# A change to a kernel

A Trainium2 kernel in Tile for eight cores. Each change is traced through the code before it is run; then its result is given, and at the end why.

## The inputs

From the reference program:

~~~python
kernel_name = 'mk_cond_resid_d2_seqx_r4_2562d1'
~~~

The reference program's inputs, by name, type and shape, before any split over the cores:

~~~text
x: bfloat16 [64, 64, 512]
cond_2048: bfloat16 [64, 512]
L0_cond_W_ih: bfloat16 [512, 1536]
L0_cond_W_hh: bfloat16 [512, 1536]
L0_cond_b_ih: bfloat16 [1536]
L0_cond_b_hh: bfloat16 [1536]
L1_cond_ada_w: bfloat16 [512, 3072]
L1_cond_ada_b: bfloat16 [3072]
L1_cond_qkv_w: bfloat16 [512, 6144]
L1_cond_qkv_b: bfloat16 [6144]
L1_cond_out_w: bfloat16 [2048, 512]
L1_cond_out_b: bfloat16 [512]
L1_cond_ffn_w1: bfloat16 [512, 2048]
L1_cond_ffn_b1: bfloat16 [2048]
L1_cond_ffn_w2: bfloat16 [2048, 512]
L1_cond_ffn_b2: bfloat16 [512]
~~~

## The kernel

This version passes the check below.

~~~python
from contextlib import ExitStack
import concourse.bass as bass
import concourse.tile as tile
from concourse import mybir
from concourse.masks import make_identity
F32 = mybir.dt.float32
BF16 = mybir.dt.bfloat16
AF = mybir.ActivationFunctionType
ALU = mybir.AluOpType
AX = mybir.AxisListType
def input_shard_spec():
    ax = ("core_a", "core_b", "hbm")
    return {"x": (ax, None, None), "cond_2048": (ax, None)}
def kernel(tc, ins, outs):
    nc = tc.nc
    P = 128
    x, cond = ins["x"], ins["cond_2048"]
    out = outs[0]
    pe, dve, act, pool_e = nc.tensor, nc.vector, nc.scalar, nc.gpsimd
    act.preload_act_table_set("sigmoid_and_others")
    with ExitStack() as es:
        es.enter_context(tc.block(schedule_with_timeline_sim=True))
        cp = es.enter_context(tc.sbuf_pool(name="const", bufs=1))
        pf = es.enter_context(tc.psum_pool(name="psf", bufs=3))
        qp = es.enter_context(tc.sbuf_pool(name="qk", bufs=1))
        gru_es = ExitStack()
        gp = gru_es.enter_context(tc.sbuf_pool(name="gru", bufs=1))
        sp = gru_es.enter_context(tc.sbuf_pool(name="st", bufs=2))
        wes = ExitStack()
        wp = wes.enter_context(tc.sbuf_pool(name="qkvw", bufs=1, side="right"))
        pp = gru_es.enter_context(tc.psum_pool(name="ps", bufs=1))
        condt = cp.tile([8, 512], BF16, name="condt")
        braw = cp.tile([24, P], BF16, name="braw")
        braw2 = cp.tile([96, P], BF16, name="braw2")
        xt = [gp.tile([P, 512], BF16, name=f"xt{c}") for c in range(4)]
        def xload(c, eng):
            for b in range(8):
                eng.dma_start(out=xt[c][16 * b:16 * b + 16, :], in_=x[b, 16 * c:16 * c + 16, :])
        xload(0, nc.sync)
        nc.scalar.dma_start(out=condt[:], in_=cond[:, :])
        for r0, nm in ((0, "L0_cond_b_ih"), (12, "L0_cond_b_hh")):
            nc.scalar.dma_start(out=braw[r0:r0 + 12, :], in_=ins[nm].rearrange("(a p) -> a p", p=P))
        wih = gp.tile([P, 4, 1536], BF16, name="wih")
        whh = gp.tile([P, 4, 1536], BF16, name="whh")
        def wload(dst, name, eng=nc.sync, cols=None):
            v = ins[name].rearrange("(k p) n -> p k n", p=P)
            for k in range(dst.shape[1]):
                eng.dma_start(out=dst[:, k, :], in_=v[:, k, :] if cols is None else v[:, k, cols])
        wload(wih, "L0_cond_W_ih")
        wload(whh, "L0_cond_W_hh")
        r0 = 0
        for nm, n in (("L1_cond_ada_b", 24), ("L1_cond_qkv_b", 48), ("L1_cond_out_b", 4), ("L1_cond_ffn_b1", 16),
                      ("L1_cond_ffn_b2", 4)):
            nc.sync.dma_start(out=braw2[r0:r0 + n, :], in_=ins[nm].rearrange("(a p) -> a p", p=P))
            r0 += n
        for c in range(1, 4):
            xload(c, nc.sync)
        adaw = [sp.tile([P, 4, 512], BF16, name="adaw") for _ in range(6)]
        for i in range(6):
            wload(adaw[i], "L1_cond_ada_w", cols=slice(i * 512, (i + 1) * 512))
        qkvw = wp.tile([P, 4, 6144], BF16, name="qkvw")
        wload(qkvw, "L1_cond_qkv_w")
        ow = cp.tile([P, 16, 512], BF16, name="ow")
        ow_v = ins["L1_cond_out_w"].rearrange("(k p) n -> p k n", p=P)
        for i in range(4):
            nc.sync.dma_start(out=ow[:, 4 * i:4 * i + 4, :], in_=ow_v[:, 4 * i:4 * i + 4, :])
        ident = cp.tile([P, P], BF16, name="ident")
        make_identity(nc, ident[:])
        ones = cp.tile([P, P], BF16, name="ones")
        pool_e.memset(ones[:], 1.0 / 512)
        onef = cp.tile([P, P], BF16, name="onef")
        pool_e.memset(onef[:], 1.0)
        mhalf = cp.tile([P, 2], F32, name="mhalf")
        pool_e.memset(mhalf[:], -0.5)
        def ftile(shape, dt=F32):
            return pf.tile(shape, dt, name="f")
        xT = cp.tile([P, 4, 8, 64], BF16, name="xT")
        def xtrans(c):
            pt = ftile([P, 4, 8, 16], BF16)
            for k in range(4):
                pe.transpose(pt[:, k].rearrange("p b t -> p (b t)"), xt[c][:, k * P:(k + 1) * P], ident[:])
            (act.copy if c % 2 else dve.tensor_copy)(xT[:, :, :, 16 * c:16 * c + 16], pt[:])
        xtrans(0)
        bias = cp.tile([P, 24], F32, name="bias")
        pt = ftile([P, 24], BF16)
        pe.transpose(pt[:], braw[:], ident[:24, :24])
        dve.tensor_copy(bias[:], pt[:])
        bsum = cp.tile([P, 12], F32, name="bsum")
        dve.tensor_add(bsum[:, 0:8], bias[:, 0:8], bias[:, 12:20])
        dve.tensor_copy(bsum[:, 8:12], bias[:, 8:12])
        H = [sp.tile([P, 2, 8, 2], BF16, name=f"H{i}", bufs=4) for i in range(2)]
        condT = cp.tile([P, 4, 8], BF16, name="condT")
        pt = ftile([P, 4, 8], BF16)
        for k in range(4):
            pe.transpose(pt[:, k], condt[:, k * P:(k + 1) * P], ident[:8, :8])
        for i in range(2):
            dve.tensor_copy(H[i][:, :, :, 1], pt[:, 2 * i:2 * i + 2])
        dve.tensor_copy(condT[:], pt[:])
        GR = [gp.tile([P, 64, 2, 8], BF16, name=f"GR{i}") for i in range(2)]
        GNZ = [gp.tile([P, 64, 48], BF16, name=f"GNZ{i}") for i in range(2)]
        for i in range(2):
            for j in range(2):
                dve.tensor_copy(GNZ[i][:, :, 16 * j:16 * j + 16:2],
                                bias[:, 20 + 2 * i + j:21 + 2 * i + j].unsqueeze(2).to_broadcast([P, 64, 8]))
        def gi(t0, nt):
            ts = slice(t0, t0 + nt)
            for g2 in range(6):
                ps = ftile([P, 2, 8, nt])
                for j in range(2):
                    g = 2 * g2 + j
                    for k in range(4):
                        pe.matmul(ps[:, j], lhsT=wih[:, k, g * P:(g + 1) * P], rhs=xT[:, k, :, ts],
                                  start=(k == 0), stop=(k == 3))
                i = g2 % 2
                if g2 < 2:
                    d = GR[i][:, ts]
                elif g2 < 4:
                    d = GNZ[i][:, ts, 32:48].rearrange("p t (j b) -> p t j b", j=2)
                else:
                    d = GNZ[i][:, ts, 1:32:2].rearrange("p t (j b) -> p t j b", j=2)
                if i == 0:
                    dve.tensor_add(d.rearrange("p t j b -> p j b t"), ps[:],
                                   bsum[:, 2 * g2:2 * g2 + 2].unsqueeze(2).unsqueeze(3).to_broadcast([P, 2, 8, nt]))
                else:
                    for j in range(2):
                        act.activation(d[:, :, j].rearrange("p t b -> p b t"), ps[:, j], AF.Identity,
                                       bias=bsum[:, 2 * g2 + j:2 * g2 + j + 1])
        D0r = [[gp.tile([P, 16, 2], F32, name=f"D0r{i}{h}") for i in range(2)] for h in range(2)]
        D0z = [[gp.tile([P, 16, 2], F32, name=f"D0z{i}{h}") for i in range(2)] for h in range(2)]
        for t_ in D0r[0] + D0z[0] + D0r[1] + D0z[1]:
            pool_e.memset(t_[:], 0.0)
        y = cp.tile([P, 4, 8, 64], BF16, name="y")
        def fl(ap):
            return ap.rearrange("p a b -> p (a b)")
        REP = 4
        def step(t, H):
            hk = [H[k // 2][:, k % 2, :, 1].unsqueeze(1).to_broadcast([P, REP, 8]) for k in range(4)]
            R = [pp.tile([P, REP, 16], F32, name=f"R{i}") for i in range(2)]
            NZ = [pp.tile([P, REP, 48], F32, name=f"NZ{i}") for i in range(2)]
            SS = pp.tile([P, 2, 32], F32, name="SS")
            for i in range(2):
                pe.matmul(R[i][:, 0], lhsT=ident[:], rhs=GR[i][:, t], start=True, stop=False, skip_group_check=True)
                pe.matmul(NZ[i][:, 0], lhsT=ident[:], rhs=GNZ[i][:, t], start=True, stop=False, skip_group_check=True)
            def mm(i, gate, ks):
                for j in range(2):
                    g = gate * 4 + 2 * i + j
                    if gate == 0:
                        o = R[i][:, :, 8 * j:8 * j + 8]
                    elif gate == 2:
                        o = NZ[i][:, 0:REP, 16 * j:16 * j + 16:2]
                    else:
                        o = NZ[i][:, 0:REP, 32 + 8 * j:40 + 8 * j]
                    for k in ks:
                        pe.matmul(o, lhsT=whh[:, k, g * P:(g + 1) * P], rhs=hk[k], start=False, stop=(k == 3),
                                  skip_group_check=True)
            for gate in (0, 2, 1):
                mm(0, gate, (0, 1))
            mm(0, 0, (2, 3))
            mm(0, 2, (2, 3))
            mm(1, 0, (0, 1, 2, 3))
            mm(0, 1, (2, 3))
            mm(1, 2, (0, 1, 2, 3))
            mm(1, 1, (0, 1, 2, 3))
            Hn = []
            for i in range(2):
                dr, dz = D0r[i][t % 2], D0z[i][t % 2]
                S = SS[:, i]
                d1 = sp.tile([P, 16, 2], F32, name=f"d1{i}")
                zt = sp.tile([P, 16], F32, name=f"zt{i}")
                act.activation(dr[:, :, 1], R[i][:, 0], AF.Sigmoid)
                dve.tensor_tensor_scan(S, fl(dr[:]), NZ[i][:, 0, 0:32], 0.0, ALU.mult, ALU.add)
                act.activation(zt[:], NZ[i][:, 0, 32:48], AF.Sigmoid)
                dve.tensor_mul(d1[:, :, 1], zt[:], fl(H[i][:, :, :, 1]))
                act.activation(dz[:, :, 1], NZ[i][:, 0, 32:48], AF.Sigmoid, scale=-1.0)
                act.activation(d1[:, :, 0], SS[:, i, 1:32:2], AF.Tanh)
                h_ = sp.tile([P, 2, 8, 2], BF16, name=f"H{i}", bufs=4)
                dve.tensor_tensor_scan(h_[:].rearrange("p k b c -> p (k b c)"), fl(dz[:]), fl(d1[:]), 0.0, ALU.mult, ALU.add)
                Hn.append(h_)
            for i in range(2):
                pool_e.tensor_add(y[:, 2 * i:2 * i + 2, :, t], xT[:, 2 * i:2 * i + 2, :, t], Hn[i][:, :, :, 1])
            return Hn
        B_ADA, B_QKV, B_OUT, B_F1, B_F2 = 0, 24, 72, 76, 92
        bias2 = cp.tile([P, 96], F32, name="bias2")
        biasb = cp.tile([P, 96], BF16, name="biasb")
        def bias_load():
            pt = ftile([P, 96], BF16)
            pe.transpose(pt[:], braw2[:], ident[:96, :96])
            dve.tensor_copy(bias2[:], pt[:])
            pool_e.tensor_copy(biasb[:], bias2[:])
        ada = cp.tile([P, 24, 8], F32, name="ada")
        def ada_all():
            for i in range(6):
                ps = ftile([P, 4, 8])
                for j in range(4):
                    for k in range(4):
                        pe.matmul(ps[:, j], lhsT=adaw[i][:, k, j * P:(j + 1) * P], rhs=condT[:, k],
                                  start=(k == 0), stop=(k == 3))
                dve.scalar_tensor_tensor(
                    ada[:, 4 * i:4 * i + 4, :], ps[:], 1.0 if i in (1, 4) else 0.0,
                    bias2[:, B_ADA + 4 * i:B_ADA + 4 * i + 4].unsqueeze(2).to_broadcast([P, 4, 8]), ALU.add, ALU.add)
        def layernorm(src, dst, i_sh, b0, nb, nt, pool, fast):
            n = nb * nt
            kw = max(1, 256 // n)
            ps = ftile([P, nb, nt])
            for k in range(4):
                pe.matmul(ps[:], lhsT=ones[:], rhs=src[:, k], start=(k == 0), stop=(k == 3))
            yc = pool.tile([P, 4, nb, nt], BF16, name="yc")
            sq = pool.tile([P, 4, nb, nt], BF16, name="sq")
            eng = dve if fast else pool_e
            for k in range(0, 4, kw):
                kr = slice(k, k + kw)
                dve.tensor_sub(yc[:, kr], src[:, kr], ps[:].unsqueeze(1).to_broadcast([P, kw, nb, nt]))
                eng.tensor_mul(sq[:, kr], yc[:, kr], yc[:, kr])
            yield
            m = (n + P - 1) // P
            p_ = min(n, P)
            ps2 = ftile([p_, m])
            for j in range(m):
                for k in range(4):
                    pe.matmul(ps2[:, j:j + 1], lhsT=sq[:, k].rearrange("p b t -> p (b t)")[:, j * p_:(j + 1) * p_],
                              rhs=ones[:, 0:1], start=(k == 0), stop=(k == 3))
            ve = pool.tile([p_, m], F32, name="ve")
            dve.tensor_scalar(ve[:], ps2[:], 1e-6, None, op0=ALU.add)
            rs = pool.tile([p_, m], F32, name="rs")
            pool_e.tensor_tensor(rs[:], ve[:], mhalf[:p_, 0:m], op=ALU.pow)
            dg = pool.tile([p_, m, p_], BF16, name="dg")
            for j in range(m):
                dve.tensor_scalar(dg[:, j], ident[:p_, :p_], rs[:, j:j + 1], None, op0=ALU.mult)
            yield
            ps3 = ftile([P, nb, nt])
            pf3 = ps3[:].rearrange("p b t -> p (b t)")
            for j in range(m):
                pe.matmul(pf3[:, j * p_:(j + 1) * p_], lhsT=onef[:p_, :], rhs=dg[:, j], start=True, stop=True)
            for k in range(0, 4, kw):
                kr = slice(k, k + kw)
                def mod(i_):
                    return ada[:, 4 * i_ + k:4 * i_ + k + kw, b0:b0 + nb].unsqueeze(3).to_broadcast([P, kw, nb, nt])
                dve.tensor_mul(yc[:, kr], yc[:, kr], ps3[:].unsqueeze(1).to_broadcast([P, kw, nb, nt]))
                e2 = eng if k < 3 else pool_e
                e2.tensor_mul(yc[:, kr], yc[:, kr], mod(i_sh + 1))
                e2.tensor_add(dst[:, kr], yc[:, kr], mod(i_sh))
        x1 = cp.tile([P, 4, 2, 8, 32], BF16, name="x1")
        q = qp.tile([P, 16, 8, 64], BF16, name="q", offset=0)
        kk = qp.tile([P, 16, 8, 64], BF16, name="kk", offset=16384)
        V = [[cp.tile([P, 2048], BF16, name=f"V{u}{g}") for g in range(2)] for u in range(2)]
        def x1ts(t0, nt):
            return x1[:, :, t0 // 32, :, t0 % 32:t0 % 32 + nt]
        def ln1(t0, nt, fast=False):
            for _ in layernorm(y[:, :, :, t0:t0 + nt], x1ts(t0, nt), 0, 0, 8, nt, sp, fast):
                pass
        def qkproj(t0, nt, heads):
            ts = slice(t0, t0 + nt)
            x1v = x1ts(t0, nt)
            hw = 256 // (8 * nt)
            for h0 in heads[::hw]:
                for isk in range(2):
                    ps = ftile([P, hw, 8, nt])
                    for j in range(hw):
                        c = (16 * isk + h0 + j) * P
                        for k in range(4):
                            pe.matmul(ps[:, j], lhsT=qkvw[:, k, c:c + P], rhs=x1v[:, k], start=(k == 0), stop=(k == 3))
                    if isk:
                        act.copy(kk[:, h0:h0 + hw, :, ts], ps[:])
                    else:
                        dve.tensor_add(q[:, h0:h0 + hw, :, ts], ps[:],
                                       bias2[:, B_QKV + h0:B_QKV + h0 + hw].unsqueeze(2).unsqueeze(3)
                                       .to_broadcast([P, hw, 8, nt]))
        def qk(t0, nt):
            ln1(t0, nt)
            qkproj(t0, nt, range(16))
        def vproj(u, g, tail=False):
            w = 512 if tail else 256
            for n in range(2048 // w):
                ps = ftile([P, w])
                for k in range(4):
                    pe.matmul(ps[:], lhsT=x1[:, k, u, 4 * g:4 * g + 4, :].rearrange("p b t -> p (b t)"),
                              rhs=qkvw[:, k, 4096 + n * w:4096 + (n + 1) * w], start=(k == 0), stop=(k == 3))
                (act.copy if tail or n % 2 else dve.tensor_copy)(V[u][g][:, n * w:(n + 1) * w], ps[:])
        gi(0, 16)
        for c in range(4):
            for t in range(16 * c, 16 * c + 16):
                H = step(t, H)
            if c < 3:
                xtrans(c + 1)
                gi(16 * c + 16, 16)
        bias_load()
        ada_all()
        qk(0, 16)
        qk(16, 16)
        vproj(0, 0)
        vproj(0, 1)
        qk(32, 16)
        qk(48, 8)
        obias = cp.tile([P, 4], F32, name="obias")
        pso = ftile([P, 4])
        for d in range(4):
            for h in range(16):
                pe.matmul(pso[:, d:d + 1], lhsT=ow[:, h, d * P:(d + 1) * P], rhs=biasb[:, B_QKV + 32 + h:B_QKV + 33 + h],
                          start=(h == 0), stop=(h == 15))
        dve.tensor_add(obias[:], pso[:], bias2[:, B_OUT:B_OUT + 4])
        ln1(56, 8, True)
        gru_es.close()
        tp = es.enter_context(tc.sbuf_pool(name="tail", bufs=1, reuse_waits="tile"))
        every = [qp.tile([P, 8, 512], BF16, name=f"every{i}", offset=8192 * i) for i in range(4)]
        w1 = tp.tile([P, 4, 2048], BF16, name="w1")
        t2 = es.enter_context(tc.sbuf_pool(name="tail2", bufs=2, reuse_waits="tile"))
        pq = es.enter_context(tc.psum_pool(name="pst", bufs=5, reuse_waits="tile"))
        wload(w1, "L1_cond_ffn_w1")
        def qtile(shape, dt=F32):
            return pq.tile(shape, dt, name="o")
        PT = [tp.tile([P, 8, 2, 128], BF16, name=f"PT{g}") for g in range(2)]
        def softmax(g, hq):
            S = qtile([P, 2, 4, 64])
            for x2 in range(2):
                for b4 in range(4):
                    for h2 in range(2):
                        h = (hq * 2 + x2) * 2 + h2
                        pe.matmul(S[h2 * 64:(h2 + 1) * 64, x2, b4, :], lhsT=q[:, h, 4 * g + b4, :],
                                  rhs=kk[:, h, 4 * g + b4, :], start=True, stop=True)
            Sv = S[:].rearrange("p x b s -> p (x b) s")
            mx = t2.tile([P, 8], F32, name="mx")
            dve.tensor_reduce(mx[:], Sv, AX.X, ALU.max)
            sx = t2.tile([P, 8, 64], F32, name="sx")
            dve.tensor_sub(sx[:], Sv, mx[:].unsqueeze(2).to_broadcast([P, 8, 64]))
            E = t2.tile([P, 8, 64], BF16, name="E", bufs=3)
            act.activation(E[:], sx[:], AF.Exp, scale=128.0 ** -0.5)
            sm = t2.tile([P, 8], F32, name="sm")
            dve.tensor_reduce(sm[:], E[:], AX.X, ALU.add)
            ri = t2.tile([P, 8], F32, name="ri")
            dve.reciprocal(ri[:], sm[:])
            Pn = t2.tile([P, 2, 2, 4, 32], BF16, name="Pn", bufs=3)
            for x2 in range(2):
                pool_e.tensor_mul(Pn[:, x2].rearrange("p u b s -> p b u s"),
                                  E[:, 4 * x2:4 * x2 + 4, :].rearrange("p b (u s) -> p b u s", u=2),
                                  ri[:, 4 * x2:4 * x2 + 4].unsqueeze(2).unsqueeze(3).to_broadcast([P, 4, 2, 32]))
            pt = ftile([P, 2, 2, 128], BF16)
            for x2 in range(2):
                for u in range(2):
                    pe.transpose(pt[:, x2, u], Pn[:, x2, u].rearrange("p b s -> p (b s)"), ident[:])
            act.copy(PT[g][:, 2 * hq:2 * hq + 2], pt[:])
        attnT = [tp.tile([P, 16, 256], BF16, name=f"attnT{g}") for g in range(2)]
        def pv(g):
            for hh in range(2):
                O = [qtile([P, 8, 64]) for _ in range(4)]
                for h8 in range(8):
                    h = hh * 8 + h8
                    for u in range(2):
                        for b4 in range(4):
                            bs = slice(32 * b4, 32 * b4 + 32)
                            pe.matmul(O[b4][:, h8, :], lhsT=V[u][g][bs, h * P:(h + 1) * P],
                                      rhs=PT[g][bs, h // 2, u, (h % 2) * 64:(h % 2) * 64 + 64],
                                      start=(u == 0), stop=(u == 1), tile_position=(32 * b4, 0))
                for b4 in range(4):
                    (act.copy if b4 % 2 else dve.tensor_copy)(
                        attnT[g][:, hh * 8:hh * 8 + 8, b4 * 64:(b4 + 1) * 64], O[b4][:])
        for hq in range(4):
            qkproj(56, 8, range(4 * hq, 4 * hq + 4))
            softmax(0, hq)
        vproj(1, 0, True)
        for hq in range(4):
            softmax(1, hq)
        vproj(1, 1, True)
        wes.close()
        t3 = es.enter_context(tc.sbuf_pool(name="tail3", bufs=1, side="right", reuse_waits="tile"))
        w2 = t3.tile([P, 16, 512], BF16, name="w2")
        mine = [t3.tile([P, 512], BF16, name=f"mine{i}") for i in range(4)]
        w2_v = ins["L1_cond_ffn_w2"].rearrange("(k p) n -> p k n", p=P)
        for i in range(4):
            nc.sync.dma_start(out=w2[:, 4 * i:4 * i + 4, :], in_=w2_v[:, 4 * i:4 * i + 4, :])
        xm = [tp.tile([P, 4, 4, 64], BF16, name=f"xm{g}") for g in range(2)]
        x2 = [tp.tile([P, 4, 4, 64], BF16, name=f"x2{g}") for g in range(2)]
        def gated(dst, ps, bcol, i_, d, b0, nb):
            dve.scalar_tensor_tensor(dst, ps, bcol, ada[:, 4 * i_ + d, b0:b0 + nb].unsqueeze(2).to_broadcast([P, nb, 64]),
                                     ALU.add, ALU.mult)
        def outproj(g):
            for d in range(4):
                ps = ftile([P, 4, 64])
                for h in range(16):
                    pe.matmul(ps[:], lhsT=ow[:, h, d * P:(d + 1) * P], rhs=attnT[g][:, h, :], start=(h == 0), stop=(h == 15))
                tmp = t2.tile([P, 4, 64], F32, name="tmp")
                gated(tmp[:], ps[:], obias[:, d:d + 1], 2, d, 4 * g, 4)
                dve.tensor_add(xm[g][:, d], tmp[:], y[:, d, 4 * g:4 * g + 4, :])
        def ln2(g):
            return layernorm(xm[g][:], x2[g][:], 3, 4 * g, 4, 64, tp, True)
        hT = [None, None]
        def ffn1(g, ms):
            if hT[g] is None:
                hT[g] = t3.tile([P, 16, 256], BF16, name=f"hT{g}")
            for m in ms:
                ps = qtile([P, 256])
                for k in range(4):
                    pe.matmul(ps[:], lhsT=w1[:, k, m * P:(m + 1) * P], rhs=x2[g][:, k].rearrange("p b t -> p (b t)"),
                              start=(k == 0), stop=(k == 3))
                act.activation(hT[g][:, m, :], ps[:], AF.Gelu, bias=bias2[:, B_F1 + m:B_F1 + m + 1])
        ov = out.rearrange("(r i b) t d -> i (b t) r d", r=8, i=4)
        def ffn2(g, j):
            i, b0 = 2 * g + j, 4 * g + 2 * j
            fin = t2.tile([P, 4, 2, 64], BF16, name="fin")
            pt = qtile([P, 4, 128], BF16)
            for d in range(4):
                ps = ftile([P, 2, 64])
                for m in range(16):
                    pe.matmul(ps[:], lhsT=w2[:, m, d * P:(d + 1) * P], rhs=hT[g][:, m, 128 * j:128 * j + 128],
                              start=(m == 0), stop=(m == 15))
                r = t2.tile([P, 2, 64], F32, name="r")
                pool_e.tensor_add(r[:], xm[g][:, d, 2 * j:2 * j + 2], y[:, d, b0:b0 + 2, :])
                tmp = t2.tile([P, 2, 64], F32, name="tmp2")
                gated(tmp[:], ps[:], bias2[:, B_F2 + d:B_F2 + d + 1], 5, d, b0, 2)
                dve.tensor_add(fin[:, d], tmp[:], r[:])
                pe.transpose(pt[:, d], fin[:, d].rearrange("p b t -> p (b t)"), ident[:])
            dve.tensor_copy(mine[i][:], pt[:].rearrange("p d n -> p (d n)"))
            with tc.collective(replica_groups=[list(range(8))], shared_outs=[every[i][:]], sems=1) as cc:
                (recv,) = cc.sems
                cc.remote_dma_broadcast_einops(every[i][:], mine[i][:], remote_sem=recv, repeat="R p f -> S p R f")
                cc.wait_inc(recv, 16, acquire=[every[i][:]])
            nc.sync.dma_start(out=ov[i], in_=every[i][:])
        pv(0)
        outproj(0)
        for _ in ln2(0):
            pass
        pv(1)
        outproj(1)
        n = 0
        for _ in ln2(1):
            ffn1(0, range(n, n + 6))
            n += 6
        ffn1(0, range(n, 16))
        ffn2(0, 0)
        ffn2(0, 1)
        ffn1(1, range(16))
        ffn2(1, 0)
        ffn2(1, 1)
~~~

## The check

Each version is built for the chip and then run in the instruction-level simulator with its race detector on. The run must end, and the outputs must be finite and agree with the reference within bounds. A version can fail by a data race, a semaphore race, a deadlock, NaN or inf, wrong values, a read of memory that it has not written, or a refusal by the build. The simulator fills memory that was never written with NaN and refuses most reads of bytes that still belong to an earlier tile. Tile gives a tile its slot at its first write; tiles of one tag take their slots in the order in which the code first writes them, while other ready work may be reordered; a deadlock over slots is found when the kernel is built. The race detector takes semaphore waits and drains, with what follows from them, as order. Queue order serves between TensorE's matmuls and transposes, except in the row-tile case below; on another engine it does not order a compute instruction's write after an earlier compute instruction's read, whatever the distance. It also counts as data races, when nothing orders them, two engines on one PSUM bank and 32-partition quadrant, reads included; two matmuls from different row tiles of one tiling mode into one bank and quadrant; and two Pool instructions in which different Q7 cores both read or both write the same 16 partitions, the cores being counted from each operand's start partition. A wait on an engine's compute instruction covers its earlier compute instructions. Most reads of SBUF or PSUM bytes last written under another tensor's name are refused, padding included.

## Change 1, to the kernel above

~~~diff
--- before.py
+++ after.py
@@ -21,7 +21,7 @@
     with ExitStack() as es:
         es.enter_context(tc.block(schedule_with_timeline_sim=True))
         cp = es.enter_context(tc.sbuf_pool(name="const", bufs=1))
-        pf = es.enter_context(tc.psum_pool(name="psf", bufs=3))
+        pf = es.enter_context(tc.psum_pool(name="psf", bufs=2))
         qp = es.enter_context(tc.sbuf_pool(name="qk", bufs=1))
         gru_es = ExitStack()
         gp = gru_es.enter_context(tc.sbuf_pool(name="gru", bufs=1))
@@ -34,12 +34,11 @@
         braw2 = cp.tile([96, P], BF16, name="braw2")
         xt = [gp.tile([P, 512], BF16, name=f"xt{c}") for c in range(4)]
         def xload(c, eng):
-            for b in range(8):
-                eng.dma_start(out=xt[c][16 * b:16 * b + 16, :], in_=x[b, 16 * c:16 * c + 16, :])
-        xload(0, nc.sync)
-        nc.scalar.dma_start(out=condt[:], in_=cond[:, :])
+            eng.dma_start(out=xt[c][:].rearrange("(b t) d -> b t d", b=8), in_=x[:, 16 * c:16 * c + 16, :])
+        xload(0, nc.scalar)
         for r0, nm in ((0, "L0_cond_b_ih"), (12, "L0_cond_b_hh")):
             nc.scalar.dma_start(out=braw[r0:r0 + 12, :], in_=ins[nm].rearrange("(a p) -> a p", p=P))
+        nc.gpsimd.dma_start(out=condt[:], in_=cond[:, :])
         wih = gp.tile([P, 4, 1536], BF16, name="wih")
         whh = gp.tile([P, 4, 1536], BF16, name="whh")
         def wload(dst, name, eng=nc.sync, cols=None):
@@ -48,18 +47,26 @@
                 eng.dma_start(out=dst[:, k, :], in_=v[:, k, :] if cols is None else v[:, k, cols])
         wload(wih, "L0_cond_W_ih")
         wload(whh, "L0_cond_W_hh")
+        xload(1, nc.sync)
+        adaw = [sp.tile([P, 4, 512], BF16, name="adaw") for _ in range(6)]
+        for i in range(2):
+            wload(adaw[i], "L1_cond_ada_w", cols=slice(i * 512, (i + 1) * 512))
         r0 = 0
         for nm, n in (("L1_cond_ada_b", 24), ("L1_cond_qkv_b", 48), ("L1_cond_out_b", 4), ("L1_cond_ffn_b1", 16),
                       ("L1_cond_ffn_b2", 4)):
             nc.sync.dma_start(out=braw2[r0:r0 + n, :], in_=ins[nm].rearrange("(a p) -> a p", p=P))
             r0 += n
-        for c in range(1, 4):
-            xload(c, nc.sync)
-        adaw = [sp.tile([P, 4, 512], BF16, name="adaw") for _ in range(6)]
-        for i in range(6):
+        qkvw = wp.tile([P, 4, 6144], BF16, name="qkvw")
+        qkv_v = ins["L1_cond_qkv_w"].rearrange("(k p) n -> p k n", p=P)
+        def qkvload(c0, n):
+            for k in range(4):
+                nc.sync.dma_start(out=qkvw[:, k, c0:c0 + n], in_=qkv_v[:, k, c0:c0 + n])
+        xload(2, nc.sync)
+        qkvload(0, 4096)
+        xload(3, nc.sync)
+        qkvload(4096, 2048)
+        for i in range(2, 6):
             wload(adaw[i], "L1_cond_ada_w", cols=slice(i * 512, (i + 1) * 512))
-        qkvw = wp.tile([P, 4, 6144], BF16, name="qkvw")
-        wload(qkvw, "L1_cond_qkv_w")
         ow = cp.tile([P, 16, 512], BF16, name="ow")
         ow_v = ins["L1_cond_out_w"].rearrange("(k p) n -> p k n", p=P)
         for i in range(4):
@@ -97,11 +104,12 @@
             dve.tensor_copy(H[i][:, :, :, 1], pt[:, 2 * i:2 * i + 2])
         dve.tensor_copy(condT[:], pt[:])
         GR = [gp.tile([P, 64, 2, 8], BF16, name=f"GR{i}") for i in range(2)]
-        GNZ = [gp.tile([P, 64, 48], BF16, name=f"GNZ{i}") for i in range(2)]
+        GN = [gp.tile([P, 64, 32], BF16, name=f"GN{i}") for i in range(2)]
+        GZ = [gp.tile([P, 64, 2, 8], BF16, name=f"GZ{i}") for i in range(2)]
         for i in range(2):
             for j in range(2):
-                dve.tensor_copy(GNZ[i][:, :, 16 * j:16 * j + 16:2],
-                                bias[:, 20 + 2 * i + j:21 + 2 * i + j].unsqueeze(2).to_broadcast([P, 64, 8]))
+                pool_e.tensor_copy(GN[i][:, :, 16 * j:16 * j + 16:2],
+                                   bias[:, 20 + 2 * i + j:21 + 2 * i + j].unsqueeze(2).to_broadcast([P, 64, 8]))
         def gi(t0, nt):
             ts = slice(t0, t0 + nt)
             for g2 in range(6):
@@ -115,9 +123,9 @@
                 if g2 < 2:
                     d = GR[i][:, ts]
                 elif g2 < 4:
-                    d = GNZ[i][:, ts, 32:48].rearrange("p t (j b) -> p t j b", j=2)
+                    d = GZ[i][:, ts]
                 else:
-                    d = GNZ[i][:, ts, 1:32:2].rearrange("p t (j b) -> p t j b", j=2)
+                    d = GN[i][:, ts, 1:32:2].rearrange("p t (j b) -> p t j b", j=2)
                 if i == 0:
                     dve.tensor_add(d.rearrange("p t j b -> p j b t"), ps[:],
                                    bsum[:, 2 * g2:2 * g2 + 2].unsqueeze(2).unsqueeze(3).to_broadcast([P, 2, 8, nt]))
@@ -136,20 +144,20 @@
         def step(t, H):
             hk = [H[k // 2][:, k % 2, :, 1].unsqueeze(1).to_broadcast([P, REP, 8]) for k in range(4)]
             R = [pp.tile([P, REP, 16], F32, name=f"R{i}") for i in range(2)]
-            NZ = [pp.tile([P, REP, 48], F32, name=f"NZ{i}") for i in range(2)]
-            SS = pp.tile([P, 2, 32], F32, name="SS")
+            N = [pp.tile([P, REP, 32], F32, name=f"N{i}") for i in range(2)]
+            Z = [pp.tile([P, REP, 16], F32, name=f"Z{i}") for i in range(2)]
             for i in range(2):
-                pe.matmul(R[i][:, 0], lhsT=ident[:], rhs=GR[i][:, t], start=True, stop=False, skip_group_check=True)
-                pe.matmul(NZ[i][:, 0], lhsT=ident[:], rhs=GNZ[i][:, t], start=True, stop=False, skip_group_check=True)
+                for d, s_ in ((R, GR), (N, GN), (Z, GZ)):
+                    pe.matmul(d[i][:, 0], lhsT=ident[:], rhs=s_[i][:, t], start=True, stop=False, skip_group_check=True)
             def mm(i, gate, ks):
                 for j in range(2):
                     g = gate * 4 + 2 * i + j
                     if gate == 0:
                         o = R[i][:, :, 8 * j:8 * j + 8]
                     elif gate == 2:
-                        o = NZ[i][:, 0:REP, 16 * j:16 * j + 16:2]
+                        o = N[i][:, :, 16 * j:16 * j + 16:2]
                     else:
-                        o = NZ[i][:, 0:REP, 32 + 8 * j:40 + 8 * j]
+                        o = Z[i][:, :, 8 * j:8 * j + 8]
                     for k in ks:
                         pe.matmul(o, lhsT=whh[:, k, g * P:(g + 1) * P], rhs=hk[k], start=False, stop=(k == 3),
                                   skip_group_check=True)
@@ -164,15 +172,15 @@
             Hn = []
             for i in range(2):
                 dr, dz = D0r[i][t % 2], D0z[i][t % 2]
-                S = SS[:, i]
+                S = sp.tile([P, 32], F32, name=f"S{i}")
                 d1 = sp.tile([P, 16, 2], F32, name=f"d1{i}")
                 zt = sp.tile([P, 16], F32, name=f"zt{i}")
                 act.activation(dr[:, :, 1], R[i][:, 0], AF.Sigmoid)
-                dve.tensor_tensor_scan(S, fl(dr[:]), NZ[i][:, 0, 0:32], 0.0, ALU.mult, ALU.add)
-                act.activation(zt[:], NZ[i][:, 0, 32:48], AF.Sigmoid)
+                dve.tensor_tensor_scan(S[:], fl(dr[:]), N[i][:, 0], 0.0, ALU.mult, ALU.add)
+                act.activation(zt[:], Z[i][:, 0], AF.Sigmoid)
                 dve.tensor_mul(d1[:, :, 1], zt[:], fl(H[i][:, :, :, 1]))
-                act.activation(dz[:, :, 1], NZ[i][:, 0, 32:48], AF.Sigmoid, scale=-1.0)
-                act.activation(d1[:, :, 0], SS[:, i, 1:32:2], AF.Tanh)
+                act.activation(dz[:, :, 1], Z[i][:, 0], AF.Sigmoid, scale=-1.0)
+                act.activation(d1[:, :, 0], S[:, 1:32:2], AF.Tanh)
                 h_ = sp.tile([P, 2, 8, 2], BF16, name=f"H{i}", bufs=4)
                 dve.tensor_tensor_scan(h_[:].rearrange("p k b c -> p (k b c)"), fl(dz[:]), fl(d1[:]), 0.0, ALU.mult, ALU.add)
                 Hn.append(h_)
@@ -198,7 +206,7 @@
                 dve.scalar_tensor_tensor(
                     ada[:, 4 * i:4 * i + 4, :], ps[:], 1.0 if i in (1, 4) else 0.0,
                     bias2[:, B_ADA + 4 * i:B_ADA + 4 * i + 4].unsqueeze(2).to_broadcast([P, 4, 8]), ALU.add, ALU.add)
-        def layernorm(src, dst, i_sh, b0, nb, nt, pool, fast):
+        def layernorm(src, dst, i_sh, b0, nb, nt, pool, fast, ftile=ftile):
             n = nb * nt
             kw = max(1, 256 // n)
             ps = ftile([P, nb, nt])
@@ -268,9 +276,9 @@
         def qk(t0, nt):
             ln1(t0, nt)
             qkproj(t0, nt, range(16))
-        def vproj(u, g, tail=False):
+        def vproj(u, g, tail=False, ns=None):
             w = 512 if tail else 256
-            for n in range(2048 // w):
+            for n in ns or range(2048 // w):
                 ps = ftile([P, w])
                 for k in range(4):
                     pe.matmul(ps[:], lhsT=x1[:, k, u, 4 * g:4 * g + 4, :].rearrange("p b t -> p (b t)"),
@@ -301,14 +309,20 @@
         ln1(56, 8, True)
         gru_es.close()
         tp = es.enter_context(tc.sbuf_pool(name="tail", bufs=1, reuse_waits="tile"))
-        every = [qp.tile([P, 8, 512], BF16, name=f"every{i}", offset=8192 * i) for i in range(4)]
+        every = {b: qp.tile([64 if b > 5 else P, 8, 512], BF16, name=f"every{b}", offset=8192 * i)
+                 for i, b in enumerate((0, 2, 4, 6, 7))}
         w1 = tp.tile([P, 4, 2048], BF16, name="w1")
         t2 = es.enter_context(tc.sbuf_pool(name="tail2", bufs=2, reuse_waits="tile"))
-        pq = es.enter_context(tc.psum_pool(name="pst", bufs=5, reuse_waits="tile"))
+        pq = es.enter_context(tc.psum_pool(name="pst", bufs=1, reuse_waits="tile"))
         wload(w1, "L1_cond_ffn_w1")
         def qtile(shape, dt=F32):
-            return pq.tile(shape, dt, name="o")
+            return pq.tile(shape, dt, name="o", bufs=4)
+        def ttile(shape, dt=BF16):
+            return pq.tile(shape, dt, name="t")
+        def ltile(shape, dt=F32):
+            return pq.tile(shape, dt, name="l")
         PT = [tp.tile([P, 8, 2, 128], BF16, name=f"PT{g}") for g in range(2)]
+        Pns = {}
         def softmax(g, hq):
             S = qtile([P, 2, 4, 64])
             for x2 in range(2):
@@ -328,19 +342,21 @@
             dve.tensor_reduce(sm[:], E[:], AX.X, ALU.add)
             ri = t2.tile([P, 8], F32, name="ri")
             dve.reciprocal(ri[:], sm[:])
-            Pn = t2.tile([P, 2, 2, 4, 32], BF16, name="Pn", bufs=3)
+            Pn = Pns[g, hq] = t2.tile([P, 2, 2, 4, 32], BF16, name="Pn", bufs=4)
             for x2 in range(2):
                 pool_e.tensor_mul(Pn[:, x2].rearrange("p u b s -> p b u s"),
                                   E[:, 4 * x2:4 * x2 + 4, :].rearrange("p b (u s) -> p b u s", u=2),
                                   ri[:, 4 * x2:4 * x2 + 4].unsqueeze(2).unsqueeze(3).to_broadcast([P, 4, 2, 32]))
-            pt = ftile([P, 2, 2, 128], BF16)
+        def probsT(g, hq):
+            Pn = Pns.pop((g, hq))
+            pt = ttile([P, 2, 2, 128])
             for x2 in range(2):
                 for u in range(2):
                     pe.transpose(pt[:, x2, u], Pn[:, x2, u].rearrange("p b s -> p (b s)"), ident[:])
             act.copy(PT[g][:, 2 * hq:2 * hq + 2], pt[:])
         attnT = [tp.tile([P, 16, 256], BF16, name=f"attnT{g}") for g in range(2)]
-        def pv(g):
-            for hh in range(2):
+        def pv(g, hhs=(0, 1)):
+            for hh in hhs:
                 O = [qtile([P, 8, 64]) for _ in range(4)]
                 for h8 in range(8):
                     h = hh * 8 + h8
@@ -353,17 +369,23 @@
                 for b4 in range(4):
                     (act.copy if b4 % 2 else dve.tensor_copy)(
                         attnT[g][:, hh * 8:hh * 8 + 8, b4 * 64:(b4 + 1) * 64], O[b4][:])
-        for hq in range(4):
-            qkproj(56, 8, range(4 * hq, 4 * hq + 4))
-            softmax(0, hq)
-        vproj(1, 0, True)
-        for hq in range(4):
-            softmax(1, hq)
-        vproj(1, 1, True)
+        seq = [(g, hq) for g in range(2) for hq in range(4)]
+        for i, (g, hq) in enumerate(seq):
+            if g == 0:
+                qkproj(56, 8, range(4 * hq, 4 * hq + 4))
+            softmax(g, hq)
+            if i >= 2:
+                probsT(*seq[i - 2])
+            if i >= 4:
+                vproj(1, i // 2 - 2, True, (2 * (i % 2), 2 * (i % 2) + 1))
+            if i == 5:
+                pv(0, (0,))
+        probsT(1, 2)
+        pv(0, (1,))
+        probsT(1, 3)
         wes.close()
         t3 = es.enter_context(tc.sbuf_pool(name="tail3", bufs=1, side="right", reuse_waits="tile"))
         w2 = t3.tile([P, 16, 512], BF16, name="w2")
-        mine = [t3.tile([P, 512], BF16, name=f"mine{i}") for i in range(4)]
         w2_v = ins["L1_cond_ffn_w2"].rearrange("(k p) n -> p k n", p=P)
         for i in range(4):
             nc.sync.dma_start(out=w2[:, 4 * i:4 * i + 4, :], in_=w2_v[:, 4 * i:4 * i + 4, :])
@@ -381,52 +403,73 @@
                 gated(tmp[:], ps[:], obias[:, d:d + 1], 2, d, 4 * g, 4)
                 dve.tensor_add(xm[g][:, d], tmp[:], y[:, d, 4 * g:4 * g + 4, :])
         def ln2(g):
-            return layernorm(xm[g][:], x2[g][:], 3, 4 * g, 4, 64, tp, True)
-        hT = [None, None]
-        def ffn1(g, ms):
-            if hT[g] is None:
-                hT[g] = t3.tile([P, 16, 256], BF16, name=f"hT{g}")
-            for m in ms:
-                ps = qtile([P, 256])
-                for k in range(4):
-                    pe.matmul(ps[:], lhsT=w1[:, k, m * P:(m + 1) * P], rhs=x2[g][:, k].rearrange("p b t -> p (b t)"),
-                              start=(k == 0), stop=(k == 3))
-                act.activation(hT[g][:, m, :], ps[:], AF.Gelu, bias=bias2[:, B_F1 + m:B_F1 + m + 1])
-        ov = out.rearrange("(r i b) t d -> i (b t) r d", r=8, i=4)
-        def ffn2(g, j):
-            i, b0 = 2 * g + j, 4 * g + 2 * j
-            fin = t2.tile([P, 4, 2, 64], BF16, name="fin")
-            pt = qtile([P, 4, 128], BF16)
+            return layernorm(xm[g][:], x2[g][:], 3, 4 * g, 4, 64, tp, True, ltile)
+        hTs = {}
+        def ffn1(b0, nb, ms=range(16)):
+            g, n = b0 // 4, nb * 64
+            if b0 not in hTs:
+                hTs[b0] = t3.tile([P, 16, n], BF16, name=f"hT{b0}")
+            hT = hTs[b0]
+            mg = 8 if nb == 1 else 1
+            xs = x2[g][:, :, b0 % 4:b0 % 4 + nb, :].rearrange("p k b t -> p k (b t)")
+            for m0 in ms[::mg]:
+                ps = qtile([P, mg, n])
+                if mg > 1:
+                    pe.matmul(ps[:], lhsT=ident[:], rhs=biasb[:, B_F1 + m0:B_F1 + m0 + mg].unsqueeze(2).to_broadcast([P, mg, n]),
+                              start=True, stop=False, skip_group_check=True)
+                for j in range(mg):
+                    m = m0 + j
+                    for k in range(4):
+                        pe.matmul(ps[:, j], lhsT=w1[:, k, m * P:(m + 1) * P], rhs=xs[:, k],
+                                  start=(mg == 1 and k == 0), stop=(k == 3), skip_group_check=mg > 1)
+                if mg > 1:
+                    act.activation(hT[:, m0:m0 + mg, :], ps[:], AF.Gelu)
+                else:
+                    act.activation(hT[:, m0, :], ps[:, 0], AF.Gelu, bias=bias2[:, B_F1 + m0:B_F1 + m0 + 1])
+        def ffn2(bh, b0, nb):
+            g, n = b0 // 4, nb * 64
+            hT = hTs[bh]
+            c0 = (b0 - bh) * 64
+            fin = t2.tile([P, 4, nb, 64], BF16, name="fin")
+            pt = ttile([n, 4, 128])
             for d in range(4):
-                ps = ftile([P, 2, 64])
+                ps = ftile([P, nb, 64])
                 for m in range(16):
-                    pe.matmul(ps[:], lhsT=w2[:, m, d * P:(d + 1) * P], rhs=hT[g][:, m, 128 * j:128 * j + 128],
+                    pe.matmul(ps[:], lhsT=w2[:, m, d * P:(d + 1) * P], rhs=hT[:, m, c0:c0 + n],
                               start=(m == 0), stop=(m == 15))
-                r = t2.tile([P, 2, 64], F32, name="r")
-                pool_e.tensor_add(r[:], xm[g][:, d, 2 * j:2 * j + 2], y[:, d, b0:b0 + 2, :])
-                tmp = t2.tile([P, 2, 64], F32, name="tmp2")
-                gated(tmp[:], ps[:], bias2[:, B_F2 + d:B_F2 + d + 1], 5, d, b0, 2)
+                r = t2.tile([P, nb, 64], F32, name="r")
+                pool_e.tensor_add(r[:], xm[g][:, d, b0 % 4:b0 % 4 + nb], y[:, d, b0:b0 + nb, :])
+                tmp = t2.tile([P, nb, 64], F32, name="tmp2")
+                gated(tmp[:], ps[:], bias2[:, B_F2 + d:B_F2 + d + 1], 5, d, b0, nb)
                 dve.tensor_add(fin[:, d], tmp[:], r[:])
                 pe.transpose(pt[:, d], fin[:, d].rearrange("p b t -> p (b t)"), ident[:])
-            dve.tensor_copy(mine[i][:], pt[:].rearrange("p d n -> p (d n)"))
-            with tc.collective(replica_groups=[list(range(8))], shared_outs=[every[i][:]], sems=1) as cc:
+            mine = t3.tile([n, 512], BF16, name=f"mine{b0}")
+            dve.tensor_copy(mine[:], pt[:].rearrange("p d n -> p (d n)"))
+            ev = every[b0]
+            with tc.collective(replica_groups=[list(range(8))], shared_outs=[ev[:]], sems=1) as cc:
                 (recv,) = cc.sems
-                cc.remote_dma_broadcast_einops(every[i][:], mine[i][:], remote_sem=recv, repeat="R p f -> S p R f")
-                cc.wait_inc(recv, 16, acquire=[every[i][:]])
-            nc.sync.dma_start(out=ov[i], in_=every[i][:])
-        pv(0)
+                cc.remote_dma_broadcast_einops(ev[:], mine[:], remote_sem=recv, repeat="R p f -> S p R f")
+                cc.wait_inc(recv, 16, acquire=[ev[:]])
+            ov = out.rearrange("(r b) t d -> r (b t) d", r=8)[:, b0 * 64:b0 * 64 + n, :]
+            nc.sync.dma_start(out=ov.rearrange("r n d -> n r d"), in_=ev[:])
         outproj(0)
-        for _ in ln2(0):
-            pass
-        pv(1)
+        l0 = ln2(0)
+        pv(1, (0,))
+        next(l0)
+        pv(1, (1,))
+        next(l0)
         outproj(1)
-        n = 0
-        for _ in ln2(1):
-            ffn1(0, range(n, n + 6))
-            n += 6
-        ffn1(0, range(n, 16))
-        ffn2(0, 0)
-        ffn2(0, 1)
-        ffn1(1, range(16))
-        ffn2(1, 0)
-        ffn2(1, 1)
+        next(l0, None)
+        l1 = ln2(1)
+        ffn1(0, 4, range(0, 4))
+        next(l1)
+        ffn1(0, 4, range(4, 8))
+        next(l1)
+        ffn1(0, 4, range(8, 12))
+        next(l1, None)
+        ffn1(0, 4, range(12, 16))
+        ffn2(0, 0, 2)
+        ffn2(0, 2, 2)
+        for b0, nb in ((4, 2), (6, 1), (7, 1)):
+            ffn1(b0, nb)
+            ffn2(b0, b0, nb)
~~~

### Trace

1. The hunks in order.
- `psf` goes from 3 to 2 bufs.
- `xload` becomes one DMA through `rearrange("(b t) d -> b t d", b=8)`. `xload(0)` moves to the ACT queue and `condt` to the Pool queue.
- The sync loads are reordered: adaw 0-1, braw2, qkvw in two column parts, then adaw 2-5.
- `GNZ` splits into `GN`/`GZ`, with `GN`'s even columns filled by Pool. `NZ` splits into PSUM `N`/`Z`. `SS` becomes an SBUF tile `S{i}`.
- `layernorm` takes an `ftile` argument and `vproj` takes `ns`.
- `every` becomes five tiles at offsets 0..32768, two of them with 64 partitions. `pst` becomes tags o (4), t (1), l (1). `Pn` has 4 bufs.
- `probsT` is split out of `softmax`, and the attention loop is pipelined.
- `mine`, `hT`, `ffn1` and `ffn2` are keyed by batch. The output view and the final order change.

2. PSUM banks. The GRU phase has psf 2 + R0,R1,N0,N1,Z0,Z1 = 8. The tail has psf 2 + o 4 + t 1 + l 1 = 8. The largest new tiles are `qtile([P, 8, 64])`, 2048 B, and `ttile([n,4,128])` in bf16, 1024 B. Every tile fits one bank.

3. `xload`. The destination dims are b (16 partitions, count 8), t (1 partition, count 16) and d (1, 512). The Trainium skill's DMA page warns that an SBUF-side pattern whose non-leading dim steps whole partitions mis-addresses. Is t such a dim? As written, yes. However, 16 rows × 8 and 1 row × 16 are in order and gapless, so they describe the same set as one partition dim of 128. The page's example, `(k p) f -> p k f`, is permuted and cannot fold that way. Whether the builder folds the split is not in the printed lines. Element order is right: partition 16b+t receives x[b,16c+t], as in the eight old DMAs. This stays open as a risk.

4. Load order. `adaw` has 2 slots, so adaw[2] waits for `ada_all` i=0 to finish reading adaw[0]. That needs condT (Pool queue), bias2 (braw2, issued before adaw[2]) and ident. xloads 1 to 3 and both qkvw parts precede adaw[2] on sync. Only adaw 3-5, `ow` and later loads stand behind it, and `ow` is first read in `pso`, after `ada_all`. There is no cycle. The qkvw column parts 0..4095 and 4096..6143 cover 6144. The braw2 rows are 24+48+4+16+4 = 96.

5. GRU step. `GN` even columns come from `pool_e.tensor_copy` (SBUF to SBUF, legal) and odd columns from `gi`. `GZ` is fully written by g2=2,3. In each bank the identity matmul with start=True on row 0 clears the bits of the whole bank. The recurrent matmuls with start=False then add in row 0, and in rows 1..3 overwrite on k=0 and add afterwards. N odd columns in row 0 keep the gi value; rows 1..3 are never read. The order for i=0 is R0, N0, Z0, each finished in its own bank, so no start hits another group. At t=0 the one slot of each tag is unused; at t=31 and at t=63 it is freed by ACT or DVE reads of the previous step, which depend only on earlier PE work. No cycle.

6. `S`. The scan takes (0,r) and (hn, gi_n): odd entries become r·hn+gi_n, and tanh reads `S[:, 1:32:2]`. Two bufs suffice. R and Z have only ACT as reader and N only DVE; Tile orders PE's writes against them.

7. `psf` at 2 slots. Does any body hold three live tiles? `layernorm` has ps, ps2 and ps3 one after another, while `qkproj`, `vproj`, `outproj` and `ada_all` hold one each. With tag l at 1 slot, ps is last read by the subs before ps2 is written, and ps2 by `ve` before ps3. Closed.

8. Attention loop. i=2..7 runs probsT on seq[0..5], and the last two follow the loop. At i=4 `vproj(1,0)` has ns (0,1), at i=5 (2,3), at i=6 `vproj(1,1)` (0,1), and at i=7 (2,3); with w=512 that is all 2048 columns. `pv(0,(0,))` at i=5 reads PT[0] indices 0..3 (hq 0,1), transposed at i=2,3, and V[1][0], complete just before. `pv(0,(1,))` reads indices 4..7, written at i=4,5. `pv(1)` comes after probsT(1,3). At most three `Pn` are live, against 4 slots. Each `O[b4]` keeps one row tile to one bank, and its four slots equal the tag's bufs; earlier `S` tiles are consumed by reductions that need no later slot.

9. `ln2` generators. There are three segments and three `next` calls each. l0 completes before l1's first `next`, so the single `yc`/`sq` slots are not held crosswise. `x2[0]` is complete before the first `ffn1(0, 4, ...)`.

10. SBUF, in bytes. GRU phase: const 48992, qp 40960, gru 46080, st 14720, qkvw 49152: 199904. Tail while qkvw lives:
- const: condt 1024, braws 512, ow 16384, three 256s, mhalf 32, xT 4096, bias 96, bsum 64, condT 64, y 4096, bias2 384, biasb 192, ada 768, x1 4096, V 16384, obias 32 = 48992.
- qp: 5 × 8192 = 40960.
- tail: w1 16384, PT 8192, attnT 16384, xm 4096, x2 4096, yc and sq 4096, ve and rs 64, dg 512 = 53824.
- tail2: mx/sm/ri 192, sx 4096, E 3072, Pn 4096, tmp 2048, fin 2048, r 1024, tmp2 1024 = 17600.
- With qkvw 49152 the sum is 210528, against 224−16 KiB, about 208 KiB. It fits by about 2,300.
- tail3 is w2 16384 + hT 16384 + mine 5120 = 37888, less than qkvw.

11. FFN. For nb=1, mg=8. The identity matmul on `biasb[...]` broadcast to [P,8,64] is 512 columns, start=True, and writes the whole bank with the bias; the 32 later matmuls all add. biasb columns 76..91 were written by `bias_load`. m0 = 0, 8 covers 16. For nb 4 or 2, mg=1 and start falls on k=0 as before. `ffn2(0,2,2)` uses c0=128 of hT0; b0=6 and 7 take `x2[1]` indices 2 and 3. For n=64 the transposes write partitions 0..63, and `mine` copies exactly those.

12. Output. Batches {0,1},{2,3},{4,5},{6},{7} give 8 per rank. `ov.rearrange("r n d -> n r d")`, [n,8,512], matches `ev`. `every` 0,2 lie over q, 4,6 over kk, and 7 on new bytes. The wait of 16 was used for 128-partition sends; whether a 64-partition broadcast adds the same count is hidden in the helper. Nothing printed changes the count.

13. Weighing. Banks, slots, generators, indices and space all close. The riskiest new access is `xt[c][:].rearrange("(b t) d -> b t d", b=8)`, whose ordered, gapless split equals rows 0..127. If it is not folded, xt would be partly unwritten and NaN or a bad read would come first. Next come the 64-partition collective and the margin of about 2,300 bytes. No certain failure was found; the forecast is a pass.

Verdict before the run: it passes the check (chance of passing: 72 in 100).

### Result

The version read memory that it had not written, or went out of bounds.

~~~text
concourse.bass_interp.WorkerFailure: Worker process crashed during simulation: 1 (exit code 1), 2 (exit code 1), 3 (exit code 1), 4 (exit code 1), 5 (exit code 1), 6 (exit code 1), 7 (exit code 1), 8 (exit code 1)
Worker 1 raised ValueError: xt0_120: access pattern [[8192, 8], [1, 8192]] at element offset 0, with 2-byte elements, spans bytes [0, 16384) of each partition, counted from the tensor's first byte there, but the tensor's bytes there are [0, 1024). On trn2 a run past the end does not wrap into the next partition: it lands on whatever is allocated after the tensor in the same one. Keep the access inside the tensor, or allocate one tensor that covers the whole range
(The other workers' errors are in this exception's `raised`, and on stderr.)
~~~

## Trying a fix

Step 3 left this risk open. The workers' message names `xt0_120`, so the fault is in `xload(0, nc.scalar)`. The new `xt[c][:].rearrange("(b t) d -> b t d", b=8)` steps 16 rows of 512 elements per b: `[8192, 8]`. The t step of 512 and the contiguous d fold into `[1, 8192]`, an element run inside one partition. At 2 bytes it spans 16384 bytes where the tile has 1024. The fold went to the inner dims, not to 128 partitions. A repair needs partitions in dim 0 alone. Eight 16-row DMAs supply it, on the queues the change chose. All four `xload` calls share the line; the other printed rearranged DMAs split only DRAM.

~~~diff
--- before.py
+++ after.py
@@ -35,5 +35,6 @@
         xt = [gp.tile([P, 512], BF16, name=f"xt{c}") for c in range(4)]
         def xload(c, eng):
-            eng.dma_start(out=xt[c][:].rearrange("(b t) d -> b t d", b=8), in_=x[:, 16 * c:16 * c + 16, :])
+            for b in range(8):
+                eng.dma_start(out=xt[c][16 * b:16 * b + 16, :], in_=x[b, 16 * c:16 * c + 16, :])
         xload(0, nc.scalar)
         for r0, nm in ((0, "L0_cond_b_ih"), (12, "L0_cond_b_hh")):
~~~

Each of the eight DMAs writes 16 partitions of 1024 bytes, so no run leaves the row and all 128 rows are written, as in the passing kernel. No tile or space total changes. The first fault stopped every worker early, so a later one may be hidden: the 64-partition broadcasts with their count of 16, or the bias matmul of `ffn1`. Both look sound, and a pass is likely. Chance of passing: 82 in 100.

The patched version passed the check.

The pass confirms that eight 16-row writes per `xload` cure the fault. It tests the later hunks only together, and the patched version was not run on a chip. The patch gives up the merged load, though not its queues or place in the order.

## Why change 1 failed

The deciding rule stands in the message and in the Trainium skill's DMA page: an SBUF operand takes its partition from dim 0 only, and every later step runs along that partition's row. Before the change each slice of 16 rows was a plain two-dim pattern, which protected the load. A chip would be harmed too: the page gives misaddressed data in unrelated SBUF bytes as measured on trn2. This kernel on a chip: not run.

The trace in hindsight. The forecast was wrong at step 3. It found the right line and the right warning, then set the warning aside because the split is "in order and gapless" and left folding as an unseen builder matter. The rule is about any later dim that steps whole partitions, not only permuted ones.

Step 3's claim that partition 16b+t receives x[b,16c+t] is false for the pattern as lowered: its dim 0 names only partitions 0, 16, ..., 112, each with a run of 16 rows.

Step 13 repeated the error by calling the split equal to "rows 0..127". It also expected an unfolded view to show first as NaN or a bad read; what came first was the refusal of an access past the end of the tensor, on the load's own destination.

Step 12 left the count of the 64-partition broadcast open. It is settled: each sender adds 2 at every receiver, 16 in all, whatever the partition count. The patched version keeps those lines.

To carry over. When several DMAs into SBUF are merged into one, write the destination pattern out as [step, count] pairs and check that only dim 0 moves across partitions and that the later dims stay inside the tensor's row. Splitting the partition dim in a view breaks this even when the rows stay in order, except for a destination walked through a DGE shape register; otherwise a split belongs on the DRAM side, or in separate DMAs.
